# A change to a kernel

A Trainium2 kernel in raw Bass. Each change is traced through the code before it is run; then its result is given, and at the end why.

## The inputs

From the reference program:

~~~python
kernel_name = 'mk_macaron_d4_jaxref_r8_278f67'
~~~

The reference program's inputs, by name, type and shape:

~~~text
L0_attn_x: float32 [1, 2048, 128]
L0_attn_Wq: float32 [128, 1024]
L0_attn_Wk: float32 [128, 256]
L0_attn_Wv: float32 [128, 256]
L0_attn_Wconv: float32 [1536, 4]
L0_attn_Wa: float32 [128, 16]
L0_attn_Walpha: float32 [128, 16]
L0_attn_Wb: float32 [128, 4]
L0_attn_A_log: float32 [16]
L0_attn_dt_bias: float32 [16]
L0_attn_norm_w: float32 [64]
L0_attn_Wo: float32 [1024, 128]
L0_ffn_router_w: float32 [8, 128]
L0_ffn_router_b: float32 [8]
L0_ffn_expert_w: float32 [8, 128, 128]
L0_ffn_expert_b: float32 [8, 128]
L1_attn_W_in: float32 [128, 384]
L1_attn_b_in: float32 [384]
L1_attn_W_out: float32 [128, 128]
L1_attn_b_out: float32 [128]
L1_ffn_rw1: float32 [128, 128]
L1_ffn_rb1: float32 [128]
L1_ffn_rw2: float32 [128, 8]
L1_ffn_rb2: float32 [8]
L1_ffn_we1: float32 [8, 128, 512]
L1_ffn_be1: float32 [8, 512]
L1_ffn_we2: float32 [8, 512, 128]
L1_ffn_be2: float32 [8, 128]
L2_attn_guidance_trajectories: float32 [64, 128]
L2_ffn_router_gate: float32 [8, 128]
L2_ffn_w_gate: float32 [8, 512, 128]
L2_ffn_router_up: float32 [8, 128]
L2_ffn_w_up: float32 [8, 512, 128]
L2_ffn_router_down: float32 [8, 512]
L2_ffn_w_down: float32 [8, 128, 512]
L3_attn_a: float32 [128]
L3_attn_b: float32 [128]
L3_attn_w_out: float32 [128, 128]
L3_attn_b_out: float32 [128]
L3_ffn_router_w: float32 [128, 16]
L3_ffn_wg_r: float32 [16, 128, 32]
L3_ffn_wu_r: float32 [16, 128, 32]
L3_ffn_wd_r: float32 [16, 32, 128]
L3_ffn_wg_s: float32 [2, 128, 64]
L3_ffn_wu_s: float32 [2, 128, 64]
L3_ffn_wd_s: float32 [2, 64, 128]
~~~

## The kernel

This version passes the check below. Parts that the changes do not touch are left out, as marked.

~~~python
import numpy as np
import concourse.bass as bass
from concourse import mybir
from contextlib import ExitStack
F32 = mybir.dt.float32
BF16 = mybir.dt.bfloat16
ACT = mybir.ActivationFunctionType
ALU = mybir.AluOpType
AX = mybir.AxisListType
P = 128
D = 128
T = 2048
TB = 512
NB = T // TB
TPB = TB // P
# ... lines 16 to 20 left out
        self.sem, self.start = sem, LEAD
# ... lines 22 to 25 left out
        self.counter, self.by, self.sem = counter, by, counter.sem
    def at(self, n):
        return self.counter.at(n + self.by)
class Kit:
# ... lines 30 to 33 left out
        psum = stack.enter_context(nc.psum_tensor("psum", [P, 8 * TB], F32))
        self.bank = [psum[:, b * TB:(b + 1) * TB] for b in range(8)]
        self.two_banks = [psum[:, b * TB:(b + 2) * TB] for b in (0, 2, 4, 6)]
        self.row_pair = [psum[:, b * TB:(b + 2) * TB] for b in (0, 6)]
    def sbuf(self, name, shape, dtype=F32):
        return self.stack.enter_context(self.nc.sbuf_tensor(name, shape, dtype))
# ... lines 40 to 50 left out
    def __call__(self, name, shape, dtype=F32):
# ... lines 52 to 60 left out
class Norm:
    def __init__(self, k, st, xn, left=0, apart=False, variance_bank=1, early=False, later=0, centre_bank=0, ln="ln"):
        self.k, self.xn, self.left, self.early = k, xn, left, early
        self.bank0, self.bank1, self.ln = k.bank[centre_bank], k.bank[variance_bank], ln
        self.square, self.sd = st("ln_square", [P, TB]), st("ln_sd", [P, P])
# ... lines 66 to 78 left out
    def here(self, n):
        return self.xn[:, bass.ds(n * TB + self.left, TB)]
    def pe_centre(self, pe, n):
# ... lines 82 to 85 left out
        pe.matmul(self.bank0[:, :], self.k.centre[:, :], self.k.x[:, bass.ts(n, TB)],
                  start=True, stop=True).then_inc(self.centred.sem, 1)
    def act_square(self, act, n):
        act.wait_ge(self.centred.sem, self.centred.at(n))
        act.activation(self.square[:, :], self.bank0[:, :], ACT.Square).then_inc(self.squared.sem, 1)
        copy = act.activation(self.here(n) if self.apart is None else self.apart[:, :], self.bank0[:, :], ACT.Copy)
        if self.early:
            copy.then_inc(self.copied.sem, 1)
    def pe_variance(self, pe, n):
# ... lines 95 to 97 left out
        for j in range(TPB):
            mm = pe.matmul(self.bank1[32 * j:32 * j + 32, 0:P], self.k.mean[:, 0:32], self.square[:, j * P:(j + 1) * P],
                           start=True, stop=True)
        mm.then_inc(self.variance.sem, 1)
    def act_deviation(self, act, n):
        act.wait_ge(self.variance.sem, self.variance.at(n))
        act.activation(self.sd[:, :], self.bank1[:, 0:P], ACT.Sqrt,
                       bias=self.k.ln_eps[:, :]).then_inc(self.deviation.sem, 1)
    def dve_invert(self, dve, n):
        dve.wait_ge(self.deviation.sem, self.deviation.at(n))
        dve.reciprocal(self.sd[:, :], self.sd[:, :]).then_inc(self.inverted.sem, 1)
# ... lines 109 to 116 stand in the diff
        here = self.here(n) if self.apart is None else self.xn[:, :]
        centred = here if self.apart is None else self.apart[:, :]
        if scale is None:
            last = dve.tensor_tensor(here, self.bank1[:, :], centred, ALU.mult)
        else:
            last = dve.scalar_tensor_tensor(here, self.bank1[:, :], scale, centred, ALU.mult, ALU.mult)
        last.then_inc(self.normed.sem, 1)
class Route:
    def __init__(self, k, st, name, experts, routers, topk, denominator, rows, bias=None, later=0, bank=1):
        self.k, self.E, self.R, self.topk, self.denominator, self.bias = k, experts, routers, topk, denominator, bias
        self.rows, self.bank1 = rows, k.bank[bank]
        W = self.W = experts * routers
        G = self.G = TPB * routers
        self.logT = k.logT[name]
        self.tok = st(name + "_tok", [P, TPB, W])
        self.top = st(name + "_top", [P, G])
        self.shift = st(name + "_shift", [P, TPB, W])
        self.expo = st(name + "_expo", [P, TPB, W])
        self.score = st(name + "_score", [P, TPB, W])
        self.best = st(name + "_best", [P, G])
        self.chosen = st(name + "_chosen", [P, TPB, W])
        self.sum = st(name + "_sum", [P, 2, G])
        self.comb = st(name + "_comb", [P, TPB, W])
        self.rest = st(name + "_rest", [P, TPB, W])
        self.parts = k.parts[name]
        self.names = [name + "_" + s for s in ("logits", "logits_out", "by_token", "shifted", "exped", "weighed", "turned", "rows")]
        (self.logits, self.logits_out, self.by_token, self.shifted, self.exped, self.weighed,
# ... lines 144 to 162 stand in the diff
    def by_group(self, t):
        return t[:, :, :].rearrange("p j (r e) -> p (j r) e", e=self.E)
    def dve_choose(self, dve, n):
        k, E, G, W, g = self.k, self.E, self.G, self.W, self.by_group
        over_e = lambda t: t.unsqueeze(2).to_broadcast([P, G, E])
# ... lines 168 to 174 stand in the diff
        dve.tensor_tensor(shift, tok, over_e(self.top[:, :]), ALU.subtract).then_inc(self.shifted.sem, 1)
        dve.drain()
        dve.scalar_tensor_tensor(score, shift, 0.0, first_of, ALU.is_equal, ALU.mult)
# ... lines 178 to 182 left out
        if self.topk == 2:
            dve.scalar_tensor_tensor(rest, chosen, -3e38, tok, ALU.mult, ALU.add)
# ... lines 185 to 196 left out
    def dve_weigh(self, dve, n):
        E, G, W, g = self.E, self.G, self.W, self.by_group
        over_e = lambda t: t.unsqueeze(2).to_broadcast([P, G, E])
# ... lines 200 to 228 left out
    def pe_turn_back(self, pe, n):
        pe.wait_ge(self.weighed.sem, self.weighed.at(n))
        turned = self.bank1[:, 0:TB // 2].bitcast(BF16)
# ... lines 232 to 234 left out
    def act_rows(self, act, n):
        act.wait_ge(self.turned.sem, self.turned.at(n))
        act.activation(self.rows[:, bass.ts(n, TB)], self.bank1[:, 0:TB // 2].bitcast(BF16),
                       ACT.Copy).then_inc(self.rows_ready.sem, 1)
class Ahead:
    def __init__(self, k, st, stage, w, loaded, xn=None, banks=(1,), later=NB, scratch=None, norm_later=NB, centre_bank=0, bank=1):
        self.k, self.stage, self.w, self.loaded, self.route = k, stage, w, loaded, None
        self.xn = k.xn if xn is None else xn
        self.norm = Norm(k, st, self.xn, variance_bank=banks[0], later=norm_later, early=(stage == "A1"),
                         centre_bank=centre_bank)
        self.second = Norm(k, st, self.xn, variance_bank=banks[1], later=norm_later, centre_bank=centre_bank) if len(banks) > 1 else None
        self.scale = w["b"] if stage == "A3" else None
        if stage == "L1":
            self.hidden = (scratch or st)("next_hidden", [P, TB])
            self.r_pre, self.r_hid = Later(k.counter("router_pre"), 0), Later(k.counter("router_hidden"), 0)
            self.route = Route(k, st, "route", 8, 1, 2, "chosen", k.rows, bias=w["rb2"], later=later)
        elif stage == "L0":
            self.route = Route(k, st, "route", 8, 1, 1, "all", k.rows, bias=w["router_b"], later=later, bank=bank)
        elif stage == "L2":
            self.route = Route(k, st, "route", 8, 2, 2, "chosen", k.rows, later=later, bank=bank)
        elif stage == "L3":
            self.route = Route(k, st, "wide_route", 16, 1, 2, "chosen+1e-9", k.rows, later=later, bank=bank)
    def pe(self, pe, step, n=0):
# ... lines 258 to 265 left out
        elif step == "hidden" and self.stage == "L1":
            pe.wait_ge(self.k.loaded, self.loaded)
            pe.wait_ge(self.norm.normed.sem, self.norm.normed.at(0))
# ... lines 269 to 280 stand in the diff
            self.route.pe_turn_back(pe, 0)
    def act(self, act, step, n=0):
# ... lines 283 to 288 left out
        elif step == "hidden" and self.stage == "L1":
            act.wait_ge(self.r_pre.sem, self.r_pre.at(0))
            act.activation(self.hidden[:, :], self.k.bank[1][:, :], ACT.Silu, bias=self.w["rb1"]).then_inc(self.r_hid.sem, 1)
        elif step == "logits":
# ... lines 293 to 308 left out
class Opening:
# ... lines 310 to 317 left out
    def pe_logits(self, pe):
        pe.wait_ge(self.weights_here, 16)
    def cast(self, eng, name):
        rows, a, b = self.where[name]
        eng.tensor_copy(self.casts[name][:, :], self.select[0:rows, a:b])
    def dve(self, dve):
# ... lines 324 to 332 left out
        dve.tensor_copy(k.ident_bf[:, :], k.ident)
# ... lines 334 to 340 left out
def two_ahead(eng, main, steps, route_step, norm_step, begun=False, norm_after=None, route_after=None, between=None):
# ... lines 342 to 349 left out
    def block_of(n, more):
        for step in range(steps):
# ... lines 352 to 356 left out
            if more > 1:
                norm_step(n + 2, step)
# ... lines 359 to 365 stand in the diff
def load_meanwhile(k, block, loads):
    k.loads += len(loads)
# ... lines 368 to 373 left out
def top1_ffn(k, w, loads=(), begun=False, follows=None, opening=None):
    nc, E = k.nc, 8
    with ExitStack() as s:
        st = lambda name, shape, dt=F32: s.enter_context(nc.sbuf_tensor(k.fresh(name), shape, dt))
        xn = k.xn
        rows = k.rows
        scaled = st("scaled", [P, 2, TB])
        norm = Norm(k, st, xn, variance_bank=5)
        route = Route(k, st, "route", E, 1, 1, "all", rows, bias=w["router_b"])
# ... lines 383 to 391 left out
                opening.pool(pool)
        @block.tensor
# ... lines 394 to 401 stand in the diff
                elif step == 1:
                    route.pe_by_token(pe, n)
# ... lines 404 to 412 left out
            def put_weights(n, e):
# ... lines 414 to 416 left out
                pe.matmul(k.bank[2 + e % 2][:, :], k.selector[E][:, e, :], rows[:, bass.ts(n, TB)],
                          start=True, stop=True).then_inc(spread.sem, 1)
            def expert(n, e):
# ... lines 420 to 429 left out
                if e == E - 1:
                    for part in range(3):
                        mm = pe.matmul(bank_y[:, :], k.expert_b_parts[:, part, :], rows[:, bass.ts(n, TB)],
# ... lines 433 to 436 left out
            def route_after(step):
                ahead.pe(pe, {0: 'hidden', 1: 'logits', 2: 'by_token', 7: 'turn'}.get(step))
# ... lines 439 to 503 left out
def top2_silu_ffn(k, w, loads=(), begun=False, follows=None):
    nc, E, C = k.nc, 8, 4
    with ExitStack() as s:
        st = lambda name, shape, dt=F32: s.enter_context(nc.sbuf_tensor(k.fresh(name), shape, dt))
        xn = k.xn
        rows = k.rows
        router_hidden = st("router_hidden", [P, TB])
        hidden = k.probs[:, :].rearrange("p (b c t) -> p b c t", b=2, c=C)
# ... lines 512 to 514 left out
        route = Route(k, st, "route", E, 1, 2, "chosen", rows, bias=w["rb2"])
        spread, spread_out = k.counter("spread"), k.counter("spread_out")
        r_pre, r_hid = k.counter("router_pre"), k.counter("router_hidden")
# ... lines 518 to 523 left out
        def _(pe):
            def prepare(n, step):
# ... lines 526 to 529 left out
                elif step == 2:
                    pe.wait_ge(norm.normed.sem, norm.normed.at(n))
                    pe.matmul(k.bank[1][:, :], w["rw1"], xn[:, bass.ts(n, TB)],
# ... lines 533 to 540 stand in the diff
                    route.pe_turn_back(pe, n)
            def first_layer(n, e):
                for c in range(C):
                    m = e * C + c
                    pe.wait_ge(act_done.sem, act_done.at(n * (E * C) + (m - 3 if m > 2 else (-2, -2, -4)[m])))
                    pe.matmul(k.bank[3 + m % 3][:, :], w["we1"][:, e, c, :], xn[:, bass.ts(n, TB)],
                              start=True, stop=True).then_inc(pre.sem, 1)
            def second_layer(n, e):
# ... lines 549 to 551 left out
                pe.matmul(k.bank[2][:, :], k.selector[E][:, e, :], rows[:, bass.ts(n, TB)],
                          start=True, stop=True).then_inc(spread.sem, 1)
                pe.wait_ge(x_done.sem, x_done.at(n * E + e - 2))
                for c in range(C):
                    pe.wait_ge(act_done.sem, act_done.at(n * (E * C) + (e * C + c)))
                    mm = pe.matmul(k.bank[6 + e % 2][:, :], w["we2"][:, e, c, :], hidden[:, e % 2, c, :],
# ... lines 558 to 571 left out
            with pe.Fori(0, NB - 1) as n:
# ... lines 573 to 585 left out
        def _(act):
            def prepare(n, step):
# ... lines 588 to 591 left out
                elif step == 2:
                    act.wait_ge(r_pre.sem, r_pre.at(n))
                    act.activation(router_hidden[:, :], k.bank[1][:, :], ACT.Silu,
                                   bias=w["rb1"]).then_inc(r_hid.sem, 1)
# ... lines 596 to 601 left out
            def hidden_of(n, e):
                act.wait_ge(y_ready.sem, y_ready.at(n * E + e - 2))
                for c in range(C):
                    act.wait_ge(pre.sem, pre.at(n * (E * C) + (e * C + c)))
                    act.activation(hidden[:, e % 2, c, :], k.bank[3 + (e * C + c) % 3][:, :], ACT.Silu,
                                   bias=w["be1"][:, e * C + c:e * C + c + 1]).then_inc(act_done.sem, 1)
            def expert(n, e):
# ... lines 609 to 614 left out
                act.activation(weight[:, e % 2, :], k.bank[2][:, :], ACT.Copy).then_inc(spread_out.sem, 1)
# ... lines 616 to 669 left out
def top2_linear_ffn(k, w, loads=(), begun=False, follows=None):
    nc, E, C = k.nc, 8, 4
    with ExitStack() as s:
        st = lambda name, shape, dt=F32: s.enter_context(nc.sbuf_tensor(k.fresh(name), shape, dt))
        xn = k.xn
        rows = k.rows
# ... lines 676 to 678 left out
        inter = k.probs[:, :].rearrange("p (b c t) -> p b c t", b=2, c=C)
# ... lines 680 to 682 left out
        route = Route(k, st, "route", E, 2, 2, "chosen", rows)
        down_route = Route(k, st, "down_route", E, 1, 2, "chosen", down_rows)
# ... lines 685 to 695 left out
        def _(pe):
            def prepare(n, step):
# ... lines 698 to 701 left out
                elif step == 1:
                    pe.wait_ge(down_route.rows_ready.sem, down_route.rows_ready.at(n - 3))
                    norm.pe_variance(pe, n)
                elif step == 2:
# ... lines 706 to 713 stand in the diff
                    route.pe_turn_back(pe, n)
            def put_weights(n, i):
                pe.wait_ge(scale.sem, scale.at(n * (2 * E) + i - 2))
                if i == 0:
                    pe.wait_ge(route.rows_ready.sem, route.rows_ready.at(n))
                pe.matmul(k.bank[2 + i % 2][:, :], k.selector[2 * E][:, i, :], rows[:, bass.ts(n, TB)],
# ... lines 720 to 746 left out
            def down(n, e, during):
                pe.wait_ge(down_spread_out.sem, down_spread_out.at(n * E + e - 1))
                if e == 0:
# ... lines 750 to 752 left out
                    pe.wait_ge(down_route.rows_ready.sem, down_route.rows_ready.at(n))
                    pe.wait_ge(inter_ready.sem, inter_ready.at(during * C + (C - 1)))
                pe.matmul(k.bank[0][:, :], k.selector[E][:, e, :], down_rows[:, bass.ts(n, TB)],
                          start=True, stop=True).then_inc(down_spread.sem, 1)
                pe.wait_ge(x_done.sem, x_done.at(n * E + e - 2))
                for c in range(C):
                    mm = pe.matmul(k.bank[6 + e % 2][:, :], w["down"][:, e, c, :],
                                   inter[:, n % 2, c, :], start=(c == 0), stop=(c == C - 1))
                mm.then_inc(y_ready.sem, 1)
            def down_prepare(n, step):
                if step == 0:
                    pe.wait_ge(inter_ready.sem, inter_ready.at(n * C + (C - 1)))
                    pe.wait_ge(route.rows_ready.sem, route.rows_ready.at(min(n + 2, NB - 1)))
# ... lines 766 to 775 stand in the diff
                    down_route.pe_turn_back(pe, n)
            for step in () if begun else (0, 1, 2, 3, 4, 7):
# ... lines 778 to 780 left out
            for n in range(NB):
                for h in range(2 * C):
# ... lines 783 to 790 left out
                    elif ahead:
                        if h == 0:
                            pe.wait_ge(down_spread_out.sem, down_spread_out.at((NB - 3) * E + (E - 1)))
                        if h == 1:
                            pe.wait_ge(down_route.rows_ready.sem, down_route.rows_ready.at(NB - 3))
                        ahead.pe(pe, ("centre", "variance", "spread", "logits", "by_token", None, None, "turn")[h])
# ... lines 797 to 818 left out
        def _(act):
# ... lines 820 to 823 left out
            def down(n, e):
                act.wait_ge(down_spread.sem, down_spread.at(n * E + e))
                act.wait_ge(x_done.sem, x_done.at(n * E + e - 2))
                act.activation(weight[:, e % 2, :], k.bank[0][:, :], ACT.Copy).then_inc(down_spread_out.sem, 1)
# ... lines 828 to 950 left out
    down_route.passed()
# ... lines 952 to 954 left out
def shared_routed_ffn(k, w, loads=(), begun=False, follows=None):
    nc, E, C = k.nc, 16, 4
    with ExitStack() as s:
        st = lambda name, shape, dt=F32: s.enter_context(nc.sbuf_tensor(k.fresh(name), shape, dt))
        xn = k.xn
        rows = k.rows
        gated = st("gated", [P, 2, TB])
        product = st("product", [P, TB])
        hidden = st("hidden", [P, 2, TB])
        norm = Norm(k, st, xn, variance_bank=7)
        route = Route(k, st, "wide_route", E, 1, 2, "chosen+1e-9", rows)
# ... lines 966 to 975 left out
        def _(pe):
# ... lines 977 to 981 left out
                elif step == 3:
                    norm.pe_spread(pe, n)
# ... lines 984 to 991 stand in the diff
                    route.pe_turn_back(pe, n)
            def gate_up(n, c):
                i = n * C1 + c
                pe.wait_ge(inter_ready.sem, inter_ready.at(i - (1 if c == 0 else 2)))
                pe.matmul(k.bank[4 + c % 2][:, :], w["gate"][:, c, :], xn[:, bass.ts(n, TB)],
# ... lines 997 to 1000 left out
                if c < C:
                    pe.matmul(k.bank[2][:, :], k.chunk_selector[:, c, :], rows[:, bass.ts(n, TB)],
                              start=True, stop=True).then_inc(spread.sem, 1)
                pe.matmul(k.bank[6][:, :], w["up"][:, c, :], xn[:, bass.ts(n, TB)],
                          start=True, stop=True).then_inc(up_ready.sem, 1)
            def down(n, c):
# ... lines 1007 to 1009 left out
                mm = pe.matmul(bank_y[:, :], w["down"][:, c, :], hidden[:, c % 2, :],
# ... lines 1011 to 1186 left out
def window_attention(k, w, follows=None):
    nc, G, NT = k.nc, 64, T // P
    V = P + G
    with ExitStack() as s:
        st = Carve(k.big_upper)
        xn = st("xn", [P, NT, V])
        parts = st("parts", [P, NT, V + 1])
        mixed = st("mixed", [P, NT, V])
        columns = lambda name: st(name, [P, NT])
# ... lines 1196 to 1213 left out
        def two_banks(b, at=0):
            return k.two_banks[at + b % 2].rearrange("p (t c) -> p t c", t=TPB)
        def tile(b, t):
            return b * TPB + t
# ... lines 1218 to 1220 left out
        def _(pe):
# ... lines 1222 to 1273 left out
            pe.matmul(k.bank[4][:, 0:G], guide_unit[:, :], k.ident[0:G, 0:G], start=True, stop=True).then_inc(guide_turn.sem, 1)
# ... lines 1275 to 1303 left out
        def _(act):
# ... lines 1305 to 1307 left out
            def deviate(b):
# ... lines 1309 to 1313 left out
                act.activation(of(rstd, b), of(var, b), ACT.Sqrt, scale=1.0 / D, bias=k.ln_eps[:, :]).then_inc(deviation.sem, 1)
# ... lines 1315 to 1333 left out
            def guide_out(b):
                act.wait_ge(guided_made.sem, guided_made.at(b))
                act.activation(guided[:, b, :], k.bank[5][0:G, :], ACT.Copy).then_inc(guided_out.sem, 1)
# ... lines 1337 to 1360 left out
        def _(dve):
# ... lines 1362 to 1385 left out
            def values(b):
                for t in range(TPB):
                    i = tile(b, t)
                    dve.tensor_scalar(parts[:, i, 0:P], parts[:, i, 0:P], weight[:, i:i + 1], None, ALU.mult)
                dve.wait_ge(exped.sem, exped.at(b))
                dve.reciprocal(of(total, b), of(total, b))
                dve.drain()
                dve.scalar_tensor_tensor(of(blend, b), of(total, b), 0.4, parts[:, b * TPB:(b + 1) * TPB, V], ALU.mult, ALU.mult)
                dve.drain()
                for t in range(TPB):
                    i = tile(b, t)
                    last = dve.tensor_scalar(parts[:, i, P:V], parts[:, i, P:V], blend[:, i:i + 1], None, ALU.mult)
                last.then_inc(values_ready.sem, 1)
# ... lines 1399 to 1448 left out
def softmax_attention(k, w, scratch, follows=None):
    nc = k.nc
    HEADS, HD, GH = 16, 8, 4
# ... lines 1452 to 1461 left out
    with ExitStack() as s:
        st = lambda name, shape, dt=F32: s.enter_context(nc.sbuf_tensor(k.fresh(name), shape, dt))
        xn = k.xn[:, :]
# ... lines 1465 to 1485 left out
        sums = low("sums", [P, 2, TB])
# ... lines 1487 to 1508 left out
        def load_row_queries(eng, g):
            for h in range(GH):
                for qp in range(2):
                    for kp in range(2):
                        at = 32 * h + 16 * qp + 8 * kp
                        eng.dma_start(row_q[g % 2][at:at + 8, :], row_parts[qp, :, g * GH + h, :]).then_inc(rows_loaded[g % 2].sem, 16)
        with nc.Block() as block:
            @block.sync
            def _(sp):
                def store_parts(n, j):
                    sp.wait_ge(split.sem, split.at(2 * n + j))
                    for part in range(3):
                        src = parts[:, n % 2, j, part, :]
                        if j == 0:
                            sp.dma_start(q_parts[part, :, n, :, :].rearrange("d h t -> h d t"), src).then_inc(kept[n % 2].sem, 16)
                            if part < 2:
                                sp.dma_start(row_parts[part, :, :, n * TB:(n + 1) * TB].rearrange("d h t -> h d t"),
                                             src).then_inc(kept[n % 2].sem, 16)
                        else:
                            sp.dma_start(k_parts[part, :, :, n * TB:(n + 1) * TB].rearrange("d h t -> h d t"),
                                         src).then_inc(kept[n % 2].sem, 16)
# ... lines 1530 to 1573 left out
                def spread_inverse(i):
# ... lines 1575 to 1579 left out
                    for h in range(GH):
                        sp.dma_start(by_sum[32 * h:32 * h + HD, :],
                                     inverse_rows[h:h + 1, :].to_broadcast([HD, TB])).then_inc(inverse_back.sem, 16)
# ... lines 1583 to 1606 left out
            def _(pool):
# ... lines 1608 to 1629 left out
                def values(g):
                    if g > 1:
                        pool.wait_ge(summed.sem, summed.at((g - 1) * QB * KT - 1))
                    bias = w["v_bias"][:, g * 32:(g + 1) * 32].rearrange("p (h d) -> p h d", d=HD)
                    for half in range(2):
                        at = slice(half * KT // 2, (half + 1) * KT // 2)
                        last = pool.tensor_tensor(v_group[g % 2][:, at, :, 0:HD],
                                                  v_all[half][:, :, g * 32:(g + 1) * 32].rearrange("p t (h d) -> p t h d", d=HD),
                                                  bias.unsqueeze(1).to_broadcast([P, KT // 2, GH, HD]), ALU.add)
                    last.then_inc(v_ready.sem, 1)
# ... lines 1640 to 1671 left out
            def _(pe):
                def item(n, which):
# ... lines 1674 to 1685 left out
                    tokens = xn[:, n * TB:(n + 1) * TB]
                    if which < 2:
                        pe.matmul(into[:, :], w["row_k" if which == 0 else "row_q"], tokens, start=True, stop=True).then_inc(row_pre.sem, 1)
                    elif which < 4:
                        pe.matmul(into[:, :], w["qk"][:, which - 2, :], tokens, start=True, stop=True).then_inc(pre.sem, 1)
# ... lines 1691 to 1802 left out
            def _(act):
                def item(n, which):
                    made = k.bank[2 + (5 * n + which) % 4]
                    if which < 2:
# ... lines 1807 to 1809 left out
                        bias = w["row_bias"][:, which:which + 1]
                        act.activation(row_whole[which], made[:, :], ACT.Identity, bias=bias)
                        act.activation(row_high[which][:, :], made[:, :], ACT.Identity, bias=bias).then_inc(row_out.sem, 1)
                    elif which < 4:
# ... lines 1814 to 1819 left out
                        act.activation(parts[:, n % 2, j, 0, :], made[:, :], ACT.Identity,
                                       bias=w["qk_bias"][:, j:j + 1]).then_inc(out.sem, 1)
                    else:
                        act.wait_ge(v_pre.sem, v_pre.at(n))
                        act.activation(v_all[n // 2][:, n % 2 * TPB:(n % 2 + 1) * TPB, :].rearrange("p t c -> p (t c)"), made[:, :],
                                       ACT.Copy).then_inc(v_out.sem, 1)
                def max_rows_out(i):
# ... lines 1827 to 1829 left out
                    act.activation(max_rows[:, :], k.bank[6][0:3 * GH * TPB, 0:P // 2].bitcast(BF16),
                                   ACT.Copy).then_inc(max_out.sem, 1)
# ... lines 1832 to 1837 left out
                def copy_sums(i):
                    act.wait_ge(summed.sem, summed.at(i * KT + (KT - 1)))
                    act.wait_ge(y_ready.sem, y_ready.at(i - 2))
                    act.activation(sums[:, i % 2, :], k.bank[5][:, :], ACT.Copy).then_inc(sums_out.sem, 1)
# ... lines 1842 to 1930 left out
def project_and_convolve(k, w, scratch, by_head):
# ... lines 1932 to 1934 left out
    xn = st("xn", [P, 3 + TB])
# ... lines 1936 to 1968 left out
    with nc.Block() as block:
# ... lines 1970 to 2018 left out
        def _(act):
# ... lines 2020 to 2029 left out
            def finish(n, j):
                if j % 3 < 2:
                    act.wait_ge(convolved.sem, convolved.at(item(n, j)))
                    src = acc[:, j % 3, :]
                else:
                    act.wait_ge(made.sem, made.at(n * TILES + j))
                    src = k.bank[6 + j // 3 % 2][:, :]
# ... lines 2037 to 2039 left out
                act.activation(out[:, j % 4, :], src, ACT.Silu).then_inc(silu.sem, 1)
# ... lines 2041 to 2060 left out
            act.activation(tmp[:, :, :], tmp[:, :, :], ACT.Ln, bias=w["one"]).then_inc(act_step.sem, 1)
# ... lines 2062 to 2169 left out
def run_chunks(k, w, scratch, by_head, follows):
    nc = k.nc
    G, R, HD, PAIRS = 4, 4, 64, 2
# ... lines 2173 to 2210 left out
    with ExitStack() as s:
# ... lines 2212 to 2216 left out
        def _(sp):
# ... lines 2218 to 2224 left out
            def load_since(c, b):
                for half in range(2):
                    rows = since_rows[bass.ds(c, 1), :, :].rearrange("c (p h r) t -> c h p (r t)", p=PAIRS, h=2)
                    sp.dma_start(since[b][halves[half], :, :, :].rearrange("q p r t -> q p (r t)"),
                                 rows[:, half, :, :].to_broadcast([64, PAIRS, R * CH])).then_inc(since_here.sem, 16)
# ... lines 2230 to 2375 left out
        def _(act):
            def copy_gates(c, b, again=True):
# ... lines 2378 to 2380 left out
                act.activation(gates[b][:, :], k.gates[:, bass.ds(c, 1), :].rearrange("p c z -> p (c z)"),
                               ACT.Copy).then_inc(gates_here.sem, 1)
            def o_copies(c):
                act.wait_ge(o_turned.sem, o_turned.at(c * 2 - 1))
                act.wait_ge(u_made.sem, u_made.at(c * 6 + 5))
                for half in range(2):
# ... lines 2387 to 2389 left out
                    act.activation(into(o), made, ACT.Copy).then_inc(o_out.sem, 1)
# ... lines 2391 to 2587 left out
ROUTE_STEPS = ("logits", "logits_out", "by_token", "shifted", "exped", "weighed", "turned", "rows")
COUNTERS = (
    ["ln_centred", "ln_copied", "ln_squared", "ln_variance", "ln_deviation", "ln_inverted", "ln_spread", "ln_normed"]
    + [f"{r}_{x}" for r in ("route", "down_route", "wide_route") for x in ROUTE_STEPS]
    + ["spread", "spread_out", "scaled", "expert_used", "y_ready", "x_done", "router_pre", "router_hidden",
# ... lines 2593 to 2611 left out
def first_weight(p, m):
    return ramp(m - 1, p) if 1 <= m <= p else 0.0
def pieces(**a):
# ... lines 2615 to 2620 stand in the diff
            for e in range(width):
                for grp in range(groups):
                    for m in range(P):
                        if of(grp, m) == e:
                            s[part * width + e, grp, m] = 1
        return np.concatenate([s.reshape(3 * width, groups * P), np.zeros((P - 3 * width, groups * P), f)], 0)
    out = {
        "const": {
            "centre": eye - f(1 / D), "mean": np.full((P, P), 1 / D, f), "ident": eye,
            "ln_eps": np.full((P, 1), LN_EPS, f),
            "descending8": np.tile(np.arange(8, 0, -1, dtype=f)[None], (P, 1)),
            "descending16": np.tile(np.arange(16, 0, -1, dtype=f)[None], (P, 1)),
        },
        "select": {
            "selector8": selector(8, 8, lambda g, m: g), "selector16": selector(16, 16, lambda g, m: g),
            "chunk_selector": selector(16, 4, lambda g, m: 4 * g + m // 32),
# ... lines 2637 to 2662 stand in the diff
        },
        "A3": {
            "w_out": a["L3_attn_w_out"].T, "a": a["L3_attn_a"][:, None], "b": a["L3_attn_b"][:, None],
            "b_out": a["L3_attn_b_out"][:, None],
        },
        "A0": {
            "proj": np.concatenate([a["L0_attn_Wq"][:, tile_features()], a["L0_attn_Wk"], a["L0_attn_Wv"]], 1),
            "conv": t(conv_by_tile(a["L0_attn_Wconv"]), 1, 0, 2).reshape(P, -1),
            "gates": np.concatenate([a["L0_attn_Wa"], a["L0_attn_Walpha"], a["L0_attn_Wb"]], 1),
            "out": t(a["L0_attn_Wo"][tile_features()].reshape(8, P, D), 1, 0, 2).reshape(P, -1),
            "norm_w": np.tile(a["L0_attn_norm_w"], 2)[:, None],
            "A_log": np.tile(a["L0_attn_A_log"][None], (P, 1)), "dt_bias": np.tile(a["L0_attn_dt_bias"][None], (P, 1)),
            "one": np.ones((P, 1), f),
            "half": np.repeat(np.eye(2, dtype=f), 64, 0),
        },
        "conv_rows": {
            "taps": np.tile(t(conv_by_tile(a["L0_attn_Wconv"])[2::3], 0, 2, 1).reshape(1, -1), (P, 1)),
        },
        "A1": {
            "qk": a["L1_attn_W_in"][:, 0:256],
            "qk_bias": a["L1_attn_b_in"][0:256].reshape(2, P).T,
            "row_k": np.repeat(a["L1_attn_W_in"][:, 128:160].reshape(D, 4, 1, 8), 4, 2).reshape(D, P),
            "row_q": np.repeat(a["L1_attn_W_in"][:, 0:32].reshape(D, 4, 1, 8), 4, 2).reshape(D, P),
            "row_bias": np.stack([np.repeat(a["L1_attn_b_in"][at:at + 32].reshape(4, 1, 8), 4, 1).reshape(P) for at in (128, 0)], 1),
            "row_less": np.stack([np.tile(np.repeat(np.array(rest, f), 8), 4) for rest in ((0, -1, 0, -1), (0, 0, -1, -1))], 1),
            "v": a["L1_attn_W_in"][:, 256:384],
            "v_bias": np.tile(a["L1_attn_b_in"][None, 256:384], (P, 1)),
            "out": np.concatenate([np.concatenate([a["L1_attn_W_out"].reshape(4, 4, 8, D), np.zeros((4, 4, 24, D), f)], 2)
                                   .reshape(4, P, D)[g] for g in range(4)], 1),
            "out_bias": a["L1_attn_b_out"][:, None],
        },
        "A2": {
            "guide_rows": a["L2_attn_guidance_trajectories"],
            "step": eye - np.eye(P, k=1, dtype=f), "step_over": -np.eye(P, k=1 - P, dtype=f),
            "band": np.array([[band_weight(t - j) for t in range(P)] for j in range(P)], f),
            "band_over": np.array([[band_weight(t + P - j) for t in range(P)] for j in range(P)], f),
            "band_first": np.array([[first_weight(t, j) if t < WIN else band_weight(t - j) for t in range(P)]
# ... lines 2700 to 2709 left out
    where, at = {}, 0
# ... lines 2711 to 2715 left out
        rows, a, b = where[name]
# ... lines 2717 to 2724 left out
def build(nc, dram, where, x_in, x_out, stages=STAGES):
    with ExitStack() as stack:
        k = Kit(nc, stack)
        resident = {g: k.sbuf("w_" + g, list(dram[g].shape)) for g in ("const", "L0")}
        width = {g: dram[g].shape[1] for g in dram}
        first = k.sbuf("w_A0_or_L3_A3", [P, max(width["A0"], width["L3"] + width["A3"])])
        k.first = first
        second = k.sbuf("w_gates_or_A1_or_A2", [P, max(NCH * GATES, width["A1"], width["A2"])])
# ... lines 2733 to 2735 left out
        big = k.sbuf("big", [P, 24576])
        resident["L2"] = big[:, 0:dram["L2"].shape[1]]
        resident["L1"] = big[:, 12500:12500 + dram["L1"].shape[1]]
# ... lines 2739 to 2750 left out
        k.probs = k.sbuf("probs", [P, 8 * TB])
        k.x = k.sbuf("x", [P, T])
        k.xn = k.sbuf("xn", [P, T])
        k.centre, k.mean, k.ident, k.ln_eps = (piece("const", n) for n in ("centre", "mean", "ident", "ln_eps"))
        k.descending = {E: piece("const", f"descending{E}") for E in (8, 16)}
        k.ident_bf = k.sbuf("ident_bf", [P, P], BF16)
        sel8 = k.sbuf("selector8_bf", [P, 8 * P], BF16)
        sel16 = k.sbuf("selector16_bf", [P, 16 * P], BF16)
        selc = k.sbuf("chunk_selector_bf", [P, 4 * P], BF16)
        k.selector = {8: sel8[:, :].rearrange("r (e m) -> r e m", m=P), 16: sel16[:, :].rearrange("r (e m) -> r e m", m=P)}
# ... lines 2761 to 2767 stand in the diff
        k.loaded = stack.enter_context(nc.semaphore("loaded"))
        k.loads = 0
        here, weights_here, x_here, select_here = (stack.enter_context(nc.semaphore(n)) for n in (
            "first_here", "first_weights_here", "x_here", "select_here"))
        stored = stack.enter_context(nc.semaphore("stored"))
        select = big[:, 12500:12500 + dram["select"].shape[1]]
        def lead(eng, part):
            for name in list(k.counters)[part::4]:
                eng.sem_inc(k.counters[name].sem, LEAD)
        with nc.Block() as block:
            @block.sync
            def _(sp):
                sp.dma_start(resident["const"][:, :], dram["const"]).then_inc(here, 16)
                sp.dma_start(k.x[:, 0:TB], x_in[:, 0:TB]).then_inc(here, 16)
                sp.dma_start(resident["L0"][:, :], dram["L0"]).then_inc(weights_here, 16)
                sp.dma_start(k.x[:, TB:T], x_in[:, TB:T]).then_inc(x_here, 16)
                sp.dma_start(select, dram["select"]).then_inc(select_here, 16)
# ... lines 2785 to 2792 stand in the diff
            @block.tensor
            def _(pe):
                lead(pe, 1)
# ... lines 2796 to 2806 left out
        L1["we1"] = L1["we1"].rearrange("d (e c h) -> d e c h", c=4, h=P)
        L1["we2"] = L1["we2"].rearrange("h (e c d) -> h e c d", c=4, d=D)
        L2 = {n: piece("L2", n) for n in where["L2"]}
# ... lines 2810 to 2816 stand in the diff
        A0 = {n: piece("A0", n) for n in where["A0"]}
        A0["proj"] = A0["proj"].rearrange("d (j c) -> d j c", c=P)
# ... lines 2819 to 2823 left out
        scratch = (nc.dram_tensor("q_parts", [3, 8, NB, 16, TB], BF16).ap(), nc.dram_tensor("k_parts", [3, 8, 16, T], BF16).ap(),
                   nc.dram_tensor("row_parts", [2, 8, 16, T], BF16).ap(),
# ... lines 2826 to 2829 left out
        weights = {"L0": L0, "A0": A0, "L1": L1, "A1": A1, "L2": L2, "A2": A2, "L3": L3, "A3": A3}
        normed_to = {"A1": k.xn[:, :], "A3": k.big_upper[:, 0:T]}
# ... lines 2832 to 2834 left out
        for i, (name, groups) in enumerate(stages):
            loads = load(*groups)
            after = stages[i + 1][0] if i + 1 < len(stages) else None
            hosts = {"L0": ("L1",), "A0": ("L0",), "L1": ("A1", "L2"), "A1": ("L1",), "L2": ("L3",), "A3": ("L3",), "A2": ("L2",), "L3": ("A3",)}
# ... lines 2839 to 2847 left out
            elif name == "L2":
                top2_linear_ffn(k, L2, loads, begun, follows)
# ... lines 2850 to 2873 left out
~~~

## The check

Each version is built for the chip and then run in the instruction-level simulator with its race detector on. The run must end, and the outputs must be finite and agree with the reference within bounds. A version can fail by a data race, a semaphore race, a deadlock, NaN or inf, wrong values, a read of memory that it has not written, or a refusal by the build. The simulator fills memory that was never written with NaN and refuses most reads of bytes that still belong to an earlier tile. The race detector takes semaphore waits and drains, with what follows from them, as order. Queue order serves between TensorE's matmuls and transposes, except in the row-tile case below; on another engine it does not order a compute instruction's write after an earlier compute instruction's read, whatever the distance. It also counts as data races, when nothing orders them, two engines on one PSUM bank and 32-partition quadrant, reads included; two matmuls from different row tiles of one tiling mode into one bank and quadrant; and two Pool instructions in which different Q7 cores both read or both write the same 16 partitions, the cores being counted from each operand's start partition. A wait on an engine's compute instruction covers its earlier compute instructions. Most reads of SBUF or PSUM bytes last written under another tensor's name are refused, padding included.

## Change 1, to the kernel above

~~~diff
--- before.py
+++ after.py
@@ -109,8 +109,9 @@
     def pe_spread(self, pe, n):
         pe.wait_ge(self.inverted.sem, self.inverted.at(n))
         for j in range(TPB):
-            mm = pe.matmul(self.bank1[:, j * P:(j + 1) * P], self.k.ident[:, 32 * j:32 * j + 1].to_broadcast([P, P]),
-                           self.sd[:, :], start=True, stop=True)
+            rows = slice(32 * j, 32 * j + 32)
+            mm = pe.matmul(self.bank1[:, j * P:(j + 1) * P], self.k.ident[rows, 32 * j:32 * j + 1].to_broadcast([32, P]),
+                           self.sd[rows, :], start=True, stop=True)
         mm.then_inc(self.spread.sem, 1)
     def dve_norm(self, dve, n, scale=None):
         dve.wait_ge(self.spread.sem, self.spread.at(n))
@@ -144,19 +145,21 @@
          self.turned, self.rows_ready) = (Later(k.counter(s), later) for s in self.names)
     def passed(self):
         self.k.passed({n: NB for n in self.names})
+    def pe_logits(self, pe, *layers):
+        for i, (router, tokens) in enumerate(layers):
+            for j in range(TPB):
+                mm = pe.matmul(self.bank1[32 * j:32 * j + 32, 0:P], router, tokens(j), start=(i == 0), stop=(i == len(layers) - 1))
+        mm.then_inc(self.logits.sem, 1)
     def act_logits_out(self, act, n):
         act.wait_ge(self.logits.sem, self.logits.at(n))
-        src = self.bank1[0:self.W, :]
+        src = self.bank1[:, 0:P]
         if self.bias is None:
-            act.activation(self.logT[0:self.W, :], src, ACT.Copy).then_inc(self.logits_out.sem, 1)
+            act.activation(self.logT[:, :], src, ACT.Copy).then_inc(self.logits_out.sem, 1)
         else:
-            act.activation(self.logT[0:self.W, :], src, ACT.Identity, bias=self.bias).then_inc(self.logits_out.sem, 1)
+            act.activation(self.logT[:, :], src, ACT.Identity, bias=self.bias).then_inc(self.logits_out.sem, 1)
     def pe_by_token(self, pe, n):
         pe.wait_ge(self.logits_out.sem, self.logits_out.at(n))
-        for j in range(TPB):
-            mm = pe.transpose(self.bank1[:, j * P:(j + 1) * P], self.logT[:, j * P:(j + 1) * P],
-                              self.k.ident[:, :])
-        mm.then_inc(self.by_token.sem, 1)
+        pe.transpose(self.bank1[:, 0:P], self.logT[:, :], self.k.ident[:, :]).then_inc(self.by_token.sem, 1)
     def dve_weights(self, dve, n):
         self.dve_choose(dve, n)
         self.dve_weigh(dve, n)
@@ -168,7 +171,7 @@
         tok, shift, score, chosen, rest = map(g, (self.tok, self.shift, self.score, self.chosen, self.rest))
         first_of = k.descending[E].unsqueeze(1).to_broadcast([P, G, E])
         dve.wait_ge(self.by_token.sem, self.by_token.at(n))
-        dve.tensor_copy(self.tok[:, :, :], self.bank1[:, :].rearrange("p (j w) -> p j w", w=P)[:, :, 0:W])
+        dve.tensor_copy(self.tok[:, :, :], self.bank1[:, 0:P].rearrange("p (j w) -> p j w", j=TPB)[:, :, 0:W])
         dve.drain()
         dve.tensor_reduce(self.top[:, :], tok, AX.X, ALU.max)
         dve.drain()
@@ -269,12 +272,12 @@
             pe.matmul(self.k.bank[1][:, :], self.w["rw1"], self.xn[:, 0:TB], start=True, stop=True).then_inc(self.r_pre.sem, 1)
         elif step == "logits" and self.stage == "L1":
             pe.wait_ge(self.r_hid.sem, self.r_hid.at(0))
-            pe.matmul(self.k.bank[1][0:8, :], self.w["rw2"], self.hidden[:, :], start=True, stop=True).then_inc(self.route.logits.sem, 1)
+            self.route.pe_logits(pe, (self.w["rw2"], lambda j: self.hidden[:, j * P:(j + 1) * P]))
         elif step == "logits":
             pe.wait_ge(self.k.loaded, self.loaded)
             pe.wait_ge(self.norm.normed.sem, self.norm.normed.at(0))
-            pe.matmul(self.route.bank1[0:self.route.W, :], self.w["router_gate_up" if self.stage == "L2" else "router"],
-                      self.xn[:, 0:TB], start=True, stop=True).then_inc(self.route.logits.sem, 1)
+            self.route.pe_logits(pe, (self.w["router_gate_up" if self.stage == "L2" else "router"],
+                                      lambda j: self.xn[:, j * P:(j + 1) * P]))
         elif step == "by_token":
             self.route.pe_by_token(pe, 0)
         elif step == "turn":
@@ -359,7 +362,7 @@
             elif more == 1 and norm_after:
                 norm_after(step)
         main(n, steps)
-    with eng.Fori(0, NB - 2) as n:
+    for n in range(NB - 2):
         block_of(n, 2)
     block_of(NB - 2, 1)
     block_of(NB - 1, 0)
@@ -394,8 +397,7 @@
         def _(pe):
             def logits(n):
                 pe.wait_ge(norm.normed.sem, norm.normed.at(n))
-                pe.matmul(k.bank[1][0:E, :], w["router"], xn[:, bass.ts(n, TB)],
-                          start=True, stop=True).then_inc(route.logits.sem, 1)
+                route.pe_logits(pe, (w["router"], lambda j: xn[:, bass.ds(n * TB + j * P, P)]))
             def route_step(n, step):
                 if step == 0:
                     logits(n)
@@ -533,8 +535,7 @@
                               start=True, stop=True).then_inc(r_pre.sem, 1)
                 elif step == 3:
                     pe.wait_ge(r_hid.sem, r_hid.at(n))
-                    pe.matmul(k.bank[1][0:E, :], w["rw2"], router_hidden[:, :],
-                              start=True, stop=True).then_inc(route.logits.sem, 1)
+                    route.pe_logits(pe, (w["rw2"], lambda j: router_hidden[:, j * P:(j + 1) * P]))
                 elif step == 4:
                     route.pe_by_token(pe, n)
                 elif step == 6:
@@ -706,8 +707,7 @@
                     norm.pe_spread(pe, n)
                 elif step == 3:
                     pe.wait_ge(norm.normed.sem, norm.normed.at(n))
-                    pe.matmul(k.bank[1][0:2 * E, :], w["router_gate_up"], xn[:, bass.ts(n, TB)],
-                              start=True, stop=True).then_inc(route.logits.sem, 1)
+                    route.pe_logits(pe, (w["router_gate_up"], lambda j: xn[:, n * TB + j * P:n * TB + (j + 1) * P]))
                 elif step == 4:
                     route.pe_by_token(pe, n)
                 elif step == 7:
@@ -766,10 +766,8 @@
                     if ahead and n == NB - 2:
                         pe.wait_ge(ahead.route.rows_ready.sem, ahead.route.rows_ready.at(0))
                     pe.wait_ge(down_route.rows_ready.sem, down_route.rows_ready.at(n - 1))
-                    for c in range(C):
-                        mm = pe.matmul(k.bank[1][0:E, :], w["router_down"][:, c, :], inter[:, n % 2, c, :],
-                                       start=(c == 0), stop=(c == C - 1))
-                    mm.then_inc(down_route.logits.sem, 1)
+                    down_route.pe_logits(pe, *((w["router_down"][:, c, :], lambda j, c=c: inter[:, n % 2, c, j * P:(j + 1) * P])
+                                               for c in range(C)))
                 elif step == 1:
                     down_route.pe_by_token(pe, n)
                 elif step == 2:
@@ -984,8 +982,7 @@
             def route_step(n, step):
                 if step == 0:
                     pe.wait_ge(norm.normed.sem, norm.normed.at(n))
-                    pe.matmul(k.bank[1][0:E, :], w["router"], xn[:, bass.ts(n, TB)],
-                              start=True, stop=True).then_inc(route.logits.sem, 1)
+                    route.pe_logits(pe, (w["router"], lambda j: xn[:, bass.ds(n * TB + j * P, P)]))
                 elif step == 1:
                     route.pe_by_token(pe, n)
                 elif step == 3:
@@ -2615,6 +2612,8 @@
     t = lambda x, *axes: np.transpose(x, axes)
     f = np.float32
     eye = np.eye(P, dtype=f)
+    to_32 = lambda router: np.concatenate([router, np.zeros(router.shape[:-1] + (32 - router.shape[-1],), f)], -1)
+    by_quarter = lambda bias: np.tile(to_32(bias), TPB)[:, None]
     def selector(width, groups, of):
         s = np.zeros((3 * width, groups, P), f)
         for part in range(3):
@@ -2637,26 +2636,26 @@
         },
         "L0": {
             "expert_w": t(a["L0_ffn_expert_w"], 2, 0, 1).reshape(D, -1),
-            "router": a["L0_ffn_router_w"].T, "router_b": a["L0_ffn_router_b"][:, None],
+            "router": to_32(a["L0_ffn_router_w"].T), "router_b": by_quarter(a["L0_ffn_router_b"]),
             "expert_b": np.concatenate([a["L0_ffn_expert_b"]] * 3 + [np.zeros((P - 24, D), f)], 0),
         },
         "L1": {
-            "rw1": a["L1_ffn_rw1"], "rb1": a["L1_ffn_rb1"][:, None], "rw2": a["L1_ffn_rw2"],
-            "rb2": a["L1_ffn_rb2"][:, None],
+            "rw1": a["L1_ffn_rw1"], "rb1": a["L1_ffn_rb1"][:, None], "rw2": to_32(a["L1_ffn_rw2"]),
+            "rb2": by_quarter(a["L1_ffn_rb2"]),
             "be1": t(a["L1_ffn_be1"].reshape(8, 4, P), 2, 0, 1).reshape(P, -1),
             "be2": a["L1_ffn_be2"].T,
             "we1": t(a["L1_ffn_we1"], 1, 0, 2).reshape(D, -1),
             "we2": t(a["L1_ffn_we2"].reshape(8, 4, P, D), 2, 0, 1, 3).reshape(P, -1),
         },
         "L2": {
-            "router_gate_up": np.concatenate([a["L2_ffn_router_gate"].T, a["L2_ffn_router_up"].T], 1),
-            "router_down": t(a["L2_ffn_router_down"].reshape(8, 4, P), 2, 1, 0).reshape(P, -1),
+            "router_gate_up": to_32(np.concatenate([a["L2_ffn_router_gate"].T, a["L2_ffn_router_up"].T], 1)),
+            "router_down": to_32(t(a["L2_ffn_router_down"].reshape(8, 4, P), 2, 1, 0)).reshape(P, -1),
             "gate": t(a["L2_ffn_w_gate"], 2, 0, 1).reshape(D, -1),
             "up": t(a["L2_ffn_w_up"], 2, 0, 1).reshape(D, -1),
             "down": t(a["L2_ffn_w_down"].reshape(8, D, 4, P), 3, 0, 2, 1).reshape(P, -1),
         },
         "L3": {
-            "router": a["L3_ffn_router_w"],
+            "router": to_32(a["L3_ffn_router_w"]),
             "gate": np.concatenate([t(a["L3_ffn_wg_r"], 1, 0, 2).reshape(D, -1), t(a["L3_ffn_wg_s"], 1, 0, 2).reshape(D, -1)], 1),
             "up": np.concatenate([t(a["L3_ffn_wu_r"], 1, 0, 2).reshape(D, -1), t(a["L3_ffn_wu_s"], 1, 0, 2).reshape(D, -1)], 1),
             "down": np.concatenate([t(a["L3_ffn_wd_r"].reshape(4, P, D), 1, 0, 2).reshape(P, -1), a["L3_ffn_wd_s"].reshape(P, D)], 1),
@@ -2761,7 +2760,7 @@
         k.chunk_selector = selc[:, :].rearrange("r (e m) -> r e m", m=P)
         k.rows = k.sbuf("rows", [P, T], BF16)
         k.down_rows = k.sbuf("down_rows", [P, T], BF16)
-        k.logT = {n: k.sbuf(n + "_logT", [P, TB]) for n in ("route", "down_route", "wide_route")}
+        k.logT = {n: k.sbuf(n + "_logT", [P, P]) for n in ("route", "down_route", "wide_route")}
         k.parts = {n: k.sbuf(n + "_parts", [P, TPB, P], BF16) for n in k.logT}
         k.expert_b_parts = k.sbuf("expert_b_parts", [P, 3, D], BF16)
         bias_rest = k.sbuf("bias_rest", [P, D])
@@ -2785,8 +2784,6 @@
                 lead(sp, 0)
             @block.gpsimd
             def _(pool):
-                for t in k.logT.values():
-                    pool.memset(t[:, :], 0.0)
                 for t in k.parts.values():
                     pool.memset(t[:, :, :], 0.0)
                 pool.drain()
@@ -2810,7 +2807,7 @@
         L2["gate"] = L2["gate"].rearrange("d (e c h) -> d e c h", c=4, h=P)
         L2["up"] = L2["up"].rearrange("d (e c h) -> d e c h", c=4, h=P)
         L2["down"] = L2["down"].rearrange("h (e c d) -> h e c d", c=4, d=D)
-        L2["router_down"] = L2["router_down"].rearrange("h (c e) -> h c e", e=8)
+        L2["router_down"] = L2["router_down"].rearrange("h (c e) -> h c e", e=32)
         L3 = {n: piece("L3", n) for n in where["L3"]}
         for n in ("gate", "up", "down"):
             L3[n] = L3[n].rearrange("d (c h) -> d c h", h=P)
~~~

### Trace

1. The hunks.
- `pe_spread`: both operands shrink from 128 partitions to `rows = slice(32 * j, 32 * j + 32)`. The output stays `bank1[:, j * P:(j + 1) * P]`.
- `Route.pe_logits` (new): four matmuls per layer into `bank1[32j:32j+32, 0:P]`, with one increment of `logits`. `act_logits_out` reads `bank1[:, 0:P]` into `logT[:, :]`, and `pe_by_token` becomes one transpose.
- `dve_choose`: `tok` is read from `bank1[:, 0:P]`, as 4 groups of 32.
- `Ahead.pe`, `top1_ffn`, `top2_silu_ffn`, `top2_linear_ffn`, `down_prepare` and `shared_routed_ffn`: their logits matmuls now go through `pe_logits`.
- `two_ahead`: `eng.Fori(0, NB - 2)` becomes a Python loop over n = 0, 1.
- Weights: routers are padded to 32 columns by `to_32`, and biases are tiled to 128 rows by `by_quarter`.
- `logT` shrinks to `[P, P]`, its memset is removed, and `router_down` is rearranged with e=32.

2. Values in `pe_spread`. For j = 1 the stationary operand is `ident[32:64, 32:33]` broadcast to `[32, P]`. Its partition 32 holds 1 and the other 31 hold 0. The moving operand is `sd[32:64, :]`. The product is `sd[32, t]` on all 128 output partitions, which equals the old product, because the dropped rows were all multiplied by 0. The start partitions 0, 32, 64 and 96 of both operands agree and are legal row positions. The arithmetic holds.

3. Placement in `pe_spread`. Which tiles of the array do the four matmuls use? With K = 32, the row position comes from where the operands start in SBUF, per the Trainium skill on TensorE packing. So j = 0, 1, 2, 3 sit in row tiles 0, 32, 64 and 96. Each has 128 stationary columns, so the tiling mode is the same for all four. The outputs are `bank1[:, 0:128]`, `[:, 128:256]`, `[:, 256:384]` and `[:, 384:512]`. In fp32 that is bytes 0-511, 512-1023, 1024-1535 and 1536-2047, all in one 2 KiB bank and each on all four quadrants. The columns are disjoint, but the bank and quadrants are shared.

4. Does anything order j = 0 before j = 1? The only wait is `pe.wait_ge(self.inverted.sem, ...)` before the loop, and the only increment is `mm.then_inc(self.spread.sem, 1)` after it. Between the four there is no wait and no drain. Queue order would serve in the old form, where every matmul used all 128 rows, but it does not serve across row tiles. The Trainium skill on PSUM says that two TensorE writes from different row tiles of one mode into one bank × quadrant raise the collision error, measured at 4 or more fp32 columns per matmul. Here each writes 128. This is a PSUM race on every call, whatever the bank.

5. Is the same trouble in `pe_logits`? There `router` is `[128, 32]` and `tokens(j)` is `[128, 128]`, so K = 128 and no row tile is involved. The outputs start at partitions 0, 32, 64 and 96, which are separate column tiles and separate quadrants. `pe_variance` has this form too: full `mean[:, 0:32]` rows into `bank1[32 * j:32 * j + 32, 0:P]`. No conflict arises.

6. Accumulation in `pe_logits` for the down router: i runs 0 to 3 outside and j 0 to 3 inside. The i = 0 matmul of quadrant j clears only the bits of that bank × quadrant j, so the four open groups sit in different quadrants. For i = 1, 2 and 3, start is False and each adds to its own quadrant. The last matmul, i = 3 and j = 3, carries the single `then_inc`; matmuls complete in program order within the same rows. `lambda j, c=c` binds c properly.

7. Is `logT` read before it is written, now that the memset is gone? The four matmuls write all 128 partitions × 128 columns of `bank1[:, 0:P]`. The padded router columns are zeros, so those rows are 0. `act_logits_out` writes all of `logT[:, :]` and `pe_by_token` waits on `logits_out`. The transpose reads no unwritten byte.

8. Layout: logit e of token group j stands at partition 32j + e, and the transpose puts it at column 32j + e of token p. `rearrange("p (j w) -> p j w", j=TPB)` gives w = 32, and `0:W` with W at most 16 picks the real ones. The bias, `by_quarter`, is `[128, 1]` and adds b[e] at 32j + e. It matches.

9. Weight space inside `big`. L2 had 16 + 32 + 3 × 4096 = 12336 columns and now has 32 + 128 + 12288 = 12448, below the 12500 where L1 starts. L1 has 128 + 1 + 32 + 1 + 32 + 8 + 8192 = 8394, ending at 20894 of 24576. `rearrange(... e=32)` fits 128 columns with c = 4. The three `logT` tensors give back 3 × 1536 bytes, and L0 grows by 24 columns, 96 bytes. No shortage comes from this.

10. `two_ahead` unrolled: trips n = 0 and 1 call `block_of(n, 2)`, then `block_of(2, 1)` and `block_of(3, 0)`. The counter targets are the same numbers as integers, and `bass.ds(n * TB + j * P, P)` for n = 3, j = 3 ends at 2048 = T. Some body lines are left out, but the printed ones accept an integer. The three engines' calls keep the same count of increments.

11. Does a different failure come before the race? Shapes match: stationary `[32, 128]`, moving `[32, 128]`, output `[128, 128]`, and 128 fp32 columns fit a bank. No build rule shown refuses row tiles into one bank, since the Trainium skill on PSUM quotes that the ISA cannot restrict it and leaves it to software. The first Norm of the first stage reaches `pe_spread` with j = 0 and j = 1 back to back, before any routing depends on it.

12. Weighing: the logits rework, the layout and the memory sums close. The row-tiled `pe_spread` does not, as four row tiles write one bank and all quadrants with nothing between them. It holds on every schedule and in every Norm. The forecast is a data race, reported as a PSUM conflict between two matmuls.

Verdict before the run: it fails with a data race (chance of passing: 4 in 100).

### Result

The version failed with a data race.

~~~text
PsumBankConflict: PSUM bank conflict (core 0): PE WRITE(psum) and the earlier PE WRITE(psum) both use PSUM bank 5, partitions 0-31, and nothing orders them: the earlier instruction is PE instruction #6 and engine PE is only synchronized with PE instructions through #5. PSUM collision: two Tensor Engine matmuls from different row tiles (stationary operands at SBUF partitions 0 and 32, tiling mode 32x128) write the same PSUM bank quadrant (partitions 0-127 and 0-127) without ordering. The PE array runs different row tiles of one tiling mode concurrently; on trn2 this is NRT error 1004 (PSUM_COLLISION) at 4 or more fp32 columns per matmul and silently wrong sums at 1-2 columns.
Prior Instruction I-257 :  PE Matmult wait:S[ln_inverted]>=5 out=[dt.float32@psum_set+2560:[[4096, 128], [1, 128]]] in=[dt.float32@ln_sd_3_set:[[128, 32], [1, 128]], dt.float32@w_const_set+256:[[409, 32], [0, 128]]] start_tensor_calc=True stop_tensor_calc=True tile_size=(32, 128) tile_position=(0, 0) 
Current Instruction I-258 :  PE Matmult out=[dt.float32@psum_set+2688:[[4096, 128], [1, 128]]] in=[dt.float32@ln_sd_3_set+4096:[[128, 32], [1, 128]], dt.float32@w_const_set+13376:[[409, 32], [0, 128]]] start_tensor_calc=True stop_tensor_calc=True tile_size=(32, 128) tile_position=(32, 0) 
~~~

## Trying a fix

Steps 3 and 4 found this fault. I-257 is j = 0 and I-258 is j = 1: positions (0, 0) and (32, 0), bank 5 at 2560 and 2688. A repair must put all four matmuls of `pe_spread` in one row tile, hence 128-partition operands.

~~~diff
--- before.py
+++ after.py
@@ -110,7 +110,6 @@
         pe.wait_ge(self.inverted.sem, self.inverted.at(n))
         for j in range(TPB):
-            rows = slice(32 * j, 32 * j + 32)
-            mm = pe.matmul(self.bank1[:, j * P:(j + 1) * P], self.k.ident[rows, 32 * j:32 * j + 1].to_broadcast([32, P]),
-                           self.sd[rows, :], start=True, stop=True)
+            mm = pe.matmul(self.bank1[:, j * P:(j + 1) * P], self.k.ident[:, 32 * j:32 * j + 1].to_broadcast([P, P]),
+                           self.sd[:, :], start=True, stop=True)
         mm.then_inc(self.spread.sem, 1)
     def dve_norm(self, dve, n, scale=None):
~~~

With 128 rows each, the four matmuls share the whole array's rows, so queue order serves; the dropped rows return only as products with 0, and `sd` is fully written. No count or space changes. The risk is what the early stop hid: the padded routers, the smaller `logT` and the unrolled `two_ahead`, partly resting on left-out lines. Their printed arithmetic closes, so a pass is likely. Chance of passing: 88 in 100.

The patched version passed the check.

The run confirms that with 128-row operands the race is gone and that nothing it hid fails this check; the patched version was not run on a chip. The patch cures the fault with no added wait. The try's "must" is too strong: waits that order the four matmuls, or a PSUM bank of its own for each row tile, would also remove the conflict. It gives up the row slicing of `pe_spread`, one hunk of the change, and keeps the rest. No other printed matmul of the change has operands sliced by `rows`, so no second place needs mending.

## Why change 1 failed

Different row tiles of one tiling mode may not write one PSUM bank and quadrant at the same time, and software must order them; queue order does not serve there. The message says so. Before the change each matmul used all 128 rows, so queue order protected the shared bank.

A chip would be harmed: the message gives error 1004 at 4 or more fp32 columns per matmul, and each matmul here has 128. This kernel itself was not run on one.

The trace in hindsight. Steps 3 and 4 decided it: they placed the four matmuls in row tiles over one bank, then found no wait between them.

Recounted: L2 is 12448 columns, L1 is 8394 and ends at 20894, and each `logT` gives back 1536 bytes.

Step 10 rested partly on left-out lines of `two_ahead`. The patched version keeps that unrolling, the `pe_logits` rework, the removed memset and the padded weights, so its pass in the simulator settles the doubts of steps 5 to 10 for that check, though no run tested any of those hunks alone.

To carry over. When a change cuts the contraction of several matmuls from 128 partitions to smaller slices that sit in different row tiles, check whether their outputs share a PSUM bank and quadrant. If they do and are of one tiling mode, queue order no longer orders them, even where the columns are disjoint; they need a wait or an explicit drain between them, separate banks or quadrants, or operands that put them in the same rows.
